# A change to a kernel

A Trainium2 kernel in raw Bass. Each change is traced through the code before it is run; then its result is given, and at the end why.

## The inputs

From the reference program:

~~~python
kernel_name = 'mk_seq_preln_d2_jaxref_r4_3c6320'
~~~

The reference program's inputs, by name, type and shape:

~~~text
L0_attn_x: float32 [16, 512, 256]
L0_attn_Wq: float32 [256, 256]
L0_attn_bq: float32 [256]
L0_attn_Wk: float32 [256, 256]
L0_attn_Wv: float32 [256, 256]
L0_attn_bv: float32 [256]
L0_attn_Wo: float32 [256, 256]
L0_attn_bo: float32 [256]
L0_ffn_w1_w: float32 [1024, 256]
L0_ffn_w1_s: float32 [1024]
L0_ffn_w2_w: float32 [1024, 256]
L0_ffn_w2_s: float32 [1024]
L0_ffn_h1_w: float32 [1024, 1024]
L0_ffn_h1_s: float32 [1024]
L0_ffn_h2_w: float32 [1024, 1024]
L0_ffn_h2_s: float32 [1024]
L0_ffn_w3_w: float32 [256, 1024]
L0_ffn_w3_s: float32 [256]
L1_attn_w_q: float32 [256, 256]
L1_attn_b_q: float32 [256]
L1_attn_w_k: float32 [256, 256]
L1_attn_b_k: float32 [256]
L1_attn_w_v: float32 [256, 256]
L1_attn_b_v: float32 [256]
L1_attn_w_out: float32 [256, 256]
L1_attn_b_out: float32 [256]
L1_ffn_weight: float32 [256, 256]
L1_ffn_aux_weight1: float32 [256, 256]
L1_ffn_aux_weight2: float32 [256, 256]
L1_ffn_bias: float32 [256]
~~~

## The kernel

This version passes the check below. Parts that the changes do not touch are left out, as marked.

~~~python
from collections import namedtuple
from contextlib import ExitStack
import numpy as np
import concourse.bass as bass
from concourse import mybir
F32 = mybir.dt.float32
F32R = mybir.dt.float32r
U16 = mybir.dt.uint16
I32 = mybir.dt.int32
ALU = mybir.AluOpType
ACT = mybir.ActivationFunctionType
AX = mybir.AxisListType
P = 128
D = 256
KD = D // P
HID = 1024
KH = HID // P
S = 512
NB = S // P
T = 16
HEAD = 16
HT = S // 2
HB = HT // P
PAIRS = KH // 2
SLOTS = 4
WHOLES = 2
RING = 4
EPS = 1e-5
LOOK = 2048
SQUARED = 768
SQ = 32
STATS = {"ln_stats": 3, "ln_pow": 1}
ADDS = {
# ... lines 34 to 48 left out
    "DNO": {"xn_ready": NB},
    "T": {"turned": 1, "xt_hi_ready": 2, "xt_lo_ready": 2},
    "AKV": {"att_fill": 1, "k_silu": 1, "phik_ready": 1},
    "AQ": {"att_fill": 2, "phiq_hi": 2, "phiq_ready": 2},
# ... lines 53 to 71 left out
RING_OF = {"": "att_fill", "a": "att_fill", "n": "att_fill", "c": "att_fill", "d": "ffn_fill"}
NOT_SEMAPHORES = {"ffn_fill", "att_fill", "a_tile"}
LATE = "ln_stats ln_pow xn_ready key_bias bias_added turned xt_hi_ready xt_lo_ready v_hi_ready z_hi_ready row_max exp_bias prob_hi_ready inverse tanh_done out_ready".split()
def own_name(name, who):
    return "late_" + name if who == "d" and name in LATE else name
def added(step):
    kind, number, who = step
    adds = ADDS[f"{kind}{number}" if kind in ("FOLD", "TAKE") else kind]
    return {RING_OF[who] if name == "att_fill" else own_name(name, who): n for name, n in adds.items()}
def steps_from(plan):
    steps = []
    for word in plan.split():
        who, _, name = word.rpartition(":")
        kind = name.rstrip("0123456789")
        digits = name[len(kind):]
        steps.append((kind, int(digits) if digits else 0, who))
    return steps
PLAN = steps_from("""
# ... lines 90 to 93 left out
def only(*whose):
    return [s for s in PLAN if s[2] in whose]
CHECKED = ["w12", "h1", "h2", "w3"]
def total(steps):
    out = {}
    for s in steps:
        for name, n in added(s).items():
            out[name] = out.get(name, 0) + n
    return out
LOOKS = [2 * KD * HID // LOOK, KH * HID // LOOK, KH * HID // LOOK, KH * D // LOOK]
Own = namedtuple("Own", "ring own xn turned xt qz kv_b values prob_t cq sm")
class Counts:
    def __init__(self, start, rate=None, it=None):
        self.now, self.rate, self.it = dict(start), rate or {}, it
        self.seen = {}
    def value(self, name, k=0):
        v = self.now.get(name, 0) + k
        r = self.rate.get(name, 0)
        return v if self.it is None or not r else self.it * r + v
    def bank(self, ring, k):
        v = self.now.get(ring, 0) + k
        n, r = v // RING + 1, self.rate.get(ring, 0) // RING
        return v % RING, (n if self.it is None or not r else self.it * r + n)
    def ago(self, ring, kind, j, late=False):
        return self.seen[kind, j, late].get(ring, 0) - self.now.get(ring, 0)
    def ahead(self, step):
        self.seen[step[0], step[1], step[2] == "d"] = dict(self.now)
        for name, n in added(step).items():
            self.now[name] = self.now.get(name, 0) + n
    def copy(self):
        other = Counts(self.now, self.rate, self.it)
        other.seen = dict(self.seen)
        return other
STAGE_OF = {"AST": "A", "BST": "B", "CST": "C", "DST": "C"}
def stage_of(step):
    return "E" if step[2] == "d" else STAGE_OF[step[0]]
def before(value):
    return None if isinstance(value, int) and value <= 1 else value - 1
PROLOGUE = steps_from("""
    a:AST a:ANO a:AB PREP a:T a:AKV0 SCALE a:AKV1 a:AKV2 a:AKV3 a:AS a:AQ a:AM LOOK00 a:AO
    n:BST0 LOOK01 n:BNO0 n:BT0 CHECK0""")
FIRST = steps_from("""
# ... lines 136 to 138 left out
BODY = PLAN
END = steps_from("""
# ... lines 141 to 144 left out
def order_from(plan):
    return [(steps_from(word.rstrip("ab"))[0], word[len(word.rstrip("ab")):]) for word in plan.split()]
PE_ORDERS = {
# ... lines 148 to 151 left out
DVE_ORDERS = {
# ... lines 153 to 156 left out
ACT_ORDERS = {
# ... lines 158 to 161 left out
POOL_ORDERS = {
# ... lines 163 to 166 left out
def build(nc, a):
    with ExitStack() as ctx:
        def sb(name, shape, dt=F32):
            return ctx.enter_context(nc.sbuf_tensor(name, shape, dt))
        def sem(name):
            return ctx.enter_context(nc.semaphore(name))
        banks = {r: [ctx.enter_context(nc.psum_tensor(f"{r}_{b}", [P, 512], F32)) for b in range(RING)]
# ... lines 174 to 181 left out
        def hi_lo(name, shape):
            return [sb(f"{name}_{part}", shape, F32R) for part in ("hi", "lo")]
# ... lines 184 to 210 left out
        xn = sb("xn", [P, NB, D])
        silu_q = xn[:].rearrange("p (k b) d -> p k (b d)", k=KD)
        xt = hi_lo("xt", [P, KD, S])
        qz_hi = sb("qz_hi", [P, KD, S], F32R)
        turned_at = -(-nc.sbuf_base // 32) * 32
        qz = [qz_hi, sb("qz_lo", [P, KD, S], F32R)]
        turned = nc.alloc_sbuf_tensor_at("turned", [P, KD, S], F32, offset=turned_at)
        kv_b = sb("kv_b", [P, NB, D])
        m_parts = sb("m_parts", [P, 2, KD, D], F32R)
# ... lines 220 to 242 left out
        def late(name, shape, at, dt=F32R):
            return nc.alloc_sbuf_tensor_at(f"late_{name}", shape, dt, offset=late_at + 4 * at)
        late_xn = late("xn", [P, NB, D], 0, F32)
        late_kv_b = late("kv_b", [P, NB, D], NB * D, F32)
        late_xt, late_qz, late_values = ([late(f"{name}_{part}", shape, (2 + 2 * n + k) * NB * D)
                                          for k, part in enumerate(("hi", "lo"))]
                                         for n, (name, shape) in enumerate((("xt", [P, KD, S]), ("qz", [P, KD, S]),
                                                                            ("values", [P, NB, D]))))
        late_turned = late("turned", [P, KD, S], 5 * NB * D, F32)
        late_prob_t = [late(f"prob_t_{part}", [P, NB, P], 8 * NB * D + n * NB * P) for n, part in enumerate(("hi", "lo"))]
        early = Own("att_fill", "", xn, turned, xt, qz, kv_b, values, prob_t, cq, sm)
        own_of = {"a": early, "c": early, "": early, "n": early,
                  "d": Own("ffn_fill", "late_", late_xn, late_turned, late_xt, late_qz, late_kv_b, late_values, late_prob_t, late_cq, late_sm)}
# ... lines 256 to 277 left out
        phases.append(dict(start))
        def steps_of(part, steps, counts, slots, order):
            at = {}
            for step in steps:
                at.setdefault(step, []).append(counts.copy())
                counts.ahead(step)
            for step, piece in order or [(step, "") for step in steps]:
                here = at[step][0] if piece == "a" else at[step].pop(0)
                if piece:
                    part(step, here, slots, piece)
                else:
                    part(step, here, slots)
        def walk_first(part, orders):
            beginning = Counts(phases[0])
            steps_of(part, PROLOGUE, beginning, {"a": 0, "n": 0}, None)
            steps_of(part, FIRST, beginning, {"": 0, "a": 1, "n": 1}, orders["FIRST"])
        def walk_rest(part, orders):
            straight = Counts(phases[2])
            for it in range(T - 2):
                straight.seen = {}
                steps_of(part, BODY, straight, {"c": it % SLOTS, "": (it + 1) % SLOTS,
                                                "a": (it + 2) % SLOTS, "n": (it + 2) % SLOTS}, orders["BODY"])
            straight.seen = {}
            steps_of(part, END, straight, {"c": (T - 2) % SLOTS, "": (T - 1) % SLOTS, "d": (T - 1) % SLOTS}, orders["END"])
        def walk_rest_looped(eng, part, orders):
            with nc.Fori(0, T - 2, engines=[eng.engine], hint_back_edge=True) as it:
                steps_of(part, BODY, Counts(phases[2], rate, it),
                         {"c": eng.snap(it % SLOTS), "": eng.snap((it + 1) % SLOTS),
                          "a": eng.snap((it + 2) % SLOTS), "n": eng.snap((it + 2) % SLOTS)}, orders["BODY"])
            steps_of(part, END, Counts(phases[3]), {"c": (T - 2) % SLOTS, "": (T - 1) % SLOTS, "d": (T - 1) % SLOTS},
                     orders["END"])
        def walk(part, orders):
            walk_first(part, orders)
            walk_rest(part, orders)
        def wait(eng, which, value):
            if value is not None and not (isinstance(value, int) and value <= 0):
                eng.wait_ge(which, value)
        def wait_apart(eng, which, value):
            if isinstance(value, int):
                eng.wait_ge(which, value)
            else:
                register = eng.to_reg(value)
                eng.wait_ge(consts, 7)
                eng.wait_ge(which, register)
        def to_fill(eng, c, ring, k):
            b, n = c.bank(ring, k)
            wait(eng, taken[ring][b], before(n))
            return banks[ring][b], full[ring][b]
        def filled(eng, c, ring, k):
            b, n = c.bank(ring, k)
            eng.wait_ge(full[ring][b], n)
            return banks[ring][b], taken[ring][b]
        def wait_taken(eng, c, ring, k):
            b, n = c.bank(ring, k)
            eng.wait_ge(taken[ring][b], n)
        two = lambda bank: bank[:].rearrange("p (a n) -> p a n", a=2)
        four = lambda bank: bank[:].rearrange("p (a n) -> p a n", a=4)
        def landed(j):
            return w_loaded[j // 10][j % 10 * 2 // LOOKS[j // 10]]
        def low_halves(j):
            halves = checked[j // 10].bitcast(U16).rearrange("p (n h) -> p n h", h=2)[:, :, 0]
            piece = halves[:, j % 10 * LOOK:(j % 10 + 1) * LOOK]
            return piece[:, :SQUARED], piece[:, SQUARED:]
        row2 = lambda row: row[:, None, :].broadcast_to([P, 2, D])
        block = ctx.enter_context(nc.Block())
        x_in = a["L0_attn_x"].rearrange("t (b p) d -> t p b d", p=P)
        x_out = a["out"].rearrange("t (b p) d -> t p b d", p=P)
        def km(name):
            return a[name].rearrange("(k p) n -> p k n", p=P)
        @block.sync
        def _(sp):
            sp.dma_start(x[:, 0], x_in[0]).then_inc(x_loaded[0], 16)
            sp.dma_start(raw_wkv[:, :, 0:D], km("wk0T")).then_inc(a_loaded, 16)
            sp.dma_start(raw_wkv[:, :, D:2 * D], km("wv0T")).then_inc(a_loaded, 16)
            sp.dma_start(raw_wq, km("wq0T")).then_inc(a_loaded, 16)
            sp.dma_start(wo[:], km("wo0T")).then_inc(a_loaded, 16)
            sp.dma_start(rows[:, 0:5, :], a["rows"][None].broadcast_to([P, 5, D])).then_inc(small_loaded, 16)
            sp.dma_start(cols[:], a["cols"]).then_inc(small_loaded, 16)
            sp.dma_start(scales[:], a["scales"]).then_inc(small_loaded, 16)
            def bounce(layer, *names):
                for name in names:
                    sp.dma_start(a["scratch_" + name], a[name]).then_inc(w_bounced[layer], 16)
            def land(layer, half, name, tile):
                k = tile.shape[1]
                sp.dma_start(tile.bitcast(F32), a["scratch_" + name].rearrange("(k p) n -> p k n", p=P)[:, :k]
                             if half == 0 else
                             a["scratch_" + name].rearrange("(k p) n -> p k n", p=P)[:, -k:])\
                  .then_inc(w_loaded[layer][half], 16)
            bounce(0, "w1T", "w2T")
            sp.dma_start(x[:, 1], x_in[1]).then_inc(x_loaded[1], 16)
            for tile, name in ((raw_f, "wfT"), (raw_a1, "L1_ffn_aux_weight1"), (raw_q, "L1_attn_w_q"),
                               (raw_k, "L1_attn_w_k"), (raw_v, "L1_attn_w_v"), (raw_out, "woutT"),
                               (raw_a2, "L1_ffn_aux_weight2")):
                sp.dma_start(tile, km(name)).then_inc(c_loaded, 16)
            sp.wait_ge(w_bounced[0], 16 * 2)
            land(0, 0, "w1T", w12[:, 0])
            land(0, 1, "w2T", w12[:, 1])
            bounce(1, "h1T")
            bounce(3, "w3T")
            sp.wait_ge(w_bounced[1], 16)
            land(1, 0, "h1T", h1[:, :KH // 2])
            land(1, 1, "h1T", h1[:, KH // 2:])
            bounce(2, "h2T")
            sp.wait_ge(w_bounced[3], 16)
            land(3, 0, "w3T", w3[:])
            sp.wait_ge(w_bounced[2], 16)
            land(2, 0, "h2T", h2[:, :KH // 2])
            land(2, 1, "h2T", h2[:, KH // 2:])
            c = Counts(phases[0])
            for step in PROLOGUE + FIRST:
                if step[:2] == ("FOLD", 1):
                    wait_taken(sp, c, "att_fill", 0)
                    wait_taken(sp, c, "att_fill", 1)
                c.ahead(step)
            for t in range(2, SLOTS):
                sp.dma_start(x[:, t], x_in[t]).then_inc(x_loaded[t], 16)
            for t in range(T - SLOTS):
                sp.wait_ge(s["out_ready"], t + 1)
                sp.dma_start(x_out[t], x[:, t % SLOTS]).then_inc(x_stored, 16)
                sp.wait_ge(x_stored, 16 * t + 16)
                sp.dma_start(x[:, t % SLOTS], x_in[t + SLOTS]).then_inc(x_loaded[t % SLOTS], 16)
            for t in range(T - SLOTS, T):
                if t == T - 1:
                    sp.wait_ge(s["late_out_ready"], 1)
                else:
                    sp.wait_ge(s["out_ready"], t + 1)
                sp.dma_start(x_out[t], x[:, t % SLOTS]).then_inc(x_stored, 16)
            sp.wait_ge(x_stored, 16 * T)
        @block.gpsimd
        def _(pool):
            pool.memset(ident[:], 0.0).then_inc(consts, 1)
            pool.memset(head_mask[:], 1.0).then_inc(consts, 1)
            pool.memset(ones[:], 1.0).then_inc(consts, 1)
            pool.memset(minus_half[:], -0.5).then_inc(consts, 1)
            pool.wait_ge(consts, 4)
            pool.affine_select(out=ident[:], in_=ident[:], compare_op=ALU.not_equal, fill=1.0, base=0,
                               pattern=[[-1, P]], channel_multiplier=1).then_inc(consts, 1)
            hm = head_mask[:].rearrange("p (g r) -> p g r", r=HEAD)
            pool.affine_select(out=hm, in_=hm, compare_op=ALU.is_ge, fill=0.0, base=0,
                               pattern=[[-HEAD, P // HEAD], [0, HEAD]], channel_multiplier=1).then_inc(consts, 1)
            pool.wait_ge(consts, 6)
            pool.affine_select(out=hm, in_=hm, compare_op=ALU.is_ge, fill=0.0, base=HEAD - 1,
                               pattern=[[HEAD, P // HEAD], [0, HEAD]], channel_multiplier=-1).then_inc(consts, 1)
            def add_bias(c, own, xs, bias_row):
                pool.wait_ge(small_loaded, 16 * 3)
                wait_apart(pool, s[own.own + "xn_ready"], c.value(own.own + "xn_ready"))
                for b in range(0, NB, 2):
                    last = pool.tensor_tensor(xs[:, b:b + 2, :], xs[:, b:b + 2, :], row2(bias_row), ALU.add)
                last.then_inc(s[own.own + "bias_added"], 1)
            def inverse_deviation(c, own, stage, nb):
                wait_apart(pool, s[own.own + "ln_stats"], c.value(own.own + "ln_stats", 3))
                pool.tensor_tensor(rstd_of[stage][:, :nb], var_eps_of[stage][:, :nb], minus_half[:, :nb], ALU.pow)\
                    .then_inc(s[own.own + "ln_pow"], 1)
            def part(step, c, slots):
                kind, j, who = step
                own = own_of[who]
                if kind in STAGE_OF:
                    inverse_deviation(c, own, stage_of(step), HB if kind == "BST" else NB)
                elif kind in ("AB", "CB"):
                    add_bias(c, own, x[:, slots[who]], bo_row if kind == "AB" else bout_row)
                elif kind == "U":
                    n = c.now.get("ffn_ready", 0)
                    pool.wait_ge(s["hi_ready"], c.value("hi_ready", 1))
                    blocks = slice(2 * j, 2 * j + 2)
                    pool.tensor_tensor(act_lo[0][:, blocks], whole[:, n % WHOLES], act_hi[0][:, blocks].bitcast(F32),
                                       ALU.subtract).then_inc(s["ffn_ready"], 1)
                elif kind == "CF":
                    for g in range(2):
                        wait_apart(pool, s[own.own + "tanh_done"], c.value(own.own + "tanh_done", g + 1))
                        xs = x[:, slots[who], 2 * g:2 * g + 2, :]
                        last = pool.tensor_tensor(xs, xs, own.kv_b[:, 2 * g:2 * g + 2, :], ALU.add)
                    last.then_inc(s[own.own + "out_ready"], 1)
            walk(part, POOL_ORDERS)
        @block.vector
        def _(dve):
            def statistics(c, own, xs, stage, nb):
                mv = mv_of[stage]
                for b in range(nb):
                    last = dve.bn_stats(st[:, b, :], xs[:, b, :])
                last.then_inc(s[own.own + "ln_stats"], 1)
                wait_apart(dve, s[own.own + "ln_stats"], c.value(own.own + "ln_stats", 1))
                for b in range(nb):
                    last = dve.bn_aggr(mv[:, b, :], st[:, b, :])
                last.then_inc(s[own.own + "ln_stats"], 1)
                dve.wait_ge(s[own.own + "ln_stats"], c.value(own.own + "ln_stats", 2))
                dve.tensor_scalar(var_eps_of[stage][:, :nb], mv[:, :nb, 1], EPS, None, ALU.add)\
                   .then_inc(s[own.own + "ln_stats"], 1)
            def normalise(c, own, xs, out, stage, nb):
                dve.wait_ge(s[own.own + "ln_pow"], c.value(own.own + "ln_pow"))
                for b in range(nb):
                    dve.tensor_scalar(out[:, b, :], xs[:, b, :], mv_of[stage][:, b, 0:1],
                                      rstd_of[stage][:, b:b + 1], ALU.subtract, ALU.mult).then_inc(s[own.own + "xn_ready"], 1)
            def part(step, c, slots):
                kind, j, who = step
                own = own_of[who]
                if kind == "AST":
                    n = c.value("a_tile")
                    dve.wait_ge(x_loaded[n % SLOTS], 16 * (n // SLOTS + 1))
                    statistics(c, own, x[:, slots[who]], "A", NB)
                elif kind == "CST":
                    wait_apart(dve, s["b_done"], c.value("b_done"))
                    statistics(c, own, x[:, slots[who]], stage_of(step), NB)
                elif kind in ("ANO", "CNO", "DNO"):
                    normalise(c, own, x[:, slots[who]], own.xn, "A" if kind == "ANO" else "E" if who == "d" else "C", NB)
                elif kind == "CQ":
                    dve.wait_ge(s[own.own + "xn_ready"], c.value(own.own + "xn_ready"))
                    for b in range(NB):
                        last = dve.tensor_tensor_reduce(own.kv_b[:, b, :], own.xn[:, b, :], u_row, 1.0, 0.0,
                                                        ALU.mult, ALU.add, own.cq[:, 0, b:b + 1])
                    last.then_inc(s[own.own + "key_bias"], 1)
                    dve.wait_ge(s[own.own + "key_bias"], c.value(own.own + "key_bias", 1))
                    dve.tensor_scalar(own.cq[:, 1, :], own.cq[:, 0, :], z_bias[:, KD:KD + 1], None, ALU.add)\
                       .then_inc(s[own.own + "key_bias"], 1)
                elif kind == "DST":
                    b, n = c.bank(own.ring, c.ago(own.ring, "CO", NB - 1, who == "d"))
                    wait_apart(dve, taken[own.ring][b], n)
                    statistics(c, own, x[:, slots[who]], stage_of(step), NB)
                elif kind == "BST":
                    xs = x[:, slots[who]]
                    if j == 0:
                        b, n = c.bank("att_fill", c.ago("att_fill", "AO", 0) + 1)
                        wait_apart(dve, taken["att_fill"][b], n)
                    statistics(c, own, xs[:, HB * j:HB * j + HB], "B", HB)
                elif kind == "BNO":
                    normalise(c, own, x[:, slots[who], HB * j:HB * j + HB], xn_b, "B", HB)
                elif kind == "T":
                    norm = "ANO" if who == "a" else "DNO" if ("DNO", 0, who == "d") in c.seen else "CNO"
                    dve.wait_ge(s[own.own + "xn_ready"],
                                c.value(own.own + "xn_ready", c.ago(own.own + "xn_ready", norm, 0, who == "d") + NB))
                    for there in range(0, P, SQ):
                        for here in range(0, P, SQ):
                            into = own.turned[there:there + SQ].rearrange("p k (b n) -> p b k n", b=NB)
                            last = dve.transpose(into[:, :, :, here:here + SQ],
                                                 own.xn[here:here + SQ].rearrange("p b (k n) -> p b k n", k=KD)
                                                 [:, :, :, there:there + SQ])
                    last.then_inc(s[own.own + "turned"], 1)
                    for k in range(KD):
                        dve.wait_ge(s[own.own + "xt_hi_ready"], c.value(own.own + "xt_hi_ready", k + 1))
                        dve.tensor_tensor(own.xt[1][:, k, :], own.turned[:, k, :], own.xt[0][:, k, :].bitcast(F32),
                                          ALU.subtract).then_inc(s[own.own + "xt_lo_ready"], 1)
                elif kind == "BT":
                    bank, out = filled(dve, c, "ffn_fill", 0)
                    dve.wait_ge(s["bt_hi"], c.value("bt_hi", 1))
                    dve.tensor_tensor(half_lo[:], two(bank), half_hi[:].bitcast(F32), ALU.subtract).then_inc(out, 1)
                elif kind == "U":
                    n = c.now.get("ffn_ready", 0)
                    wait_taken(dve, c, "ffn_fill", 0)
                    bank, out = filled(dve, c, "ffn_fill", 1)
                    wait(dve, s["ffn_ready"], c.value("ffn_ready", 1 - WHOLES))
                    for o in range(2):
                        last = dve.scalar_tensor_tensor(whole[:, n % WHOLES, o, :], two(bank)[:, o, :],
                                                        scales[:, 1, 2 * j + o:2 * j + o + 1],
                                                        gated[:, j % 2, o, :], ALU.mult, ALU.mult)
                    last.then_inc(out, 1)
                    wait_taken(dve, c, "ffn_fill", 1)
                    dve.tensor_copy(act_hi[0][:, 2 * j:2 * j + 2], whole[:, n % WHOLES]).then_inc(s["hi_ready"], 1)
                elif kind in ("G", "H"):
                    n, dst, blocks = c.now.get("ffn_ready", 0), 1 if kind == "G" else 0, slice(2 * j, 2 * j + 2)
                    wait_taken(dve, c, "ffn_fill", 0)
                    dve.tensor_copy(act_hi[dst][:, blocks], whole[:, n % WHOLES]).then_inc(s["hi_ready"], 1)
                    dve.wait_ge(s["hi_ready"], c.value("hi_ready", 1))
                    dve.tensor_tensor(act_lo[dst][:, blocks], whole[:, n % WHOLES], act_hi[dst][:, blocks].bitcast(F32),
                                      ALU.subtract).then_inc(s["ffn_ready"], 1)
                elif kind == "W":
                    bank, out = filled(dve, c, "ffn_fill", 0)
                    dve.tensor_tensor(w_tmp[:], two(bank), row2(s3_row), ALU.mult).then_inc(out, 1)
                    wait_taken(dve, c, "ffn_fill", 0)
                    xs = x[:, slots[who], HB * j:HB * j + HB, :]
                    dve.tensor_tensor(xs, xs, w_tmp[:], ALU.add).then_inc(s["b_done"], 1)
                elif kind == "AKV":
                    if j == 0 and c.it is None:
                        dve.wait_ge(small_loaded, 16 * 3)
                    if j == 0:
                        wait(dve, s[own.own + "out_ready"], c.value(own.own + "out_ready"))
                    dve.wait_ge(s["k_silu"], c.value("k_silu", 1))
                    bank, out = filled(dve, c, "att_fill", 0)
                    dve.tensor_tensor(kv_b[:, j, :], bank[:, D:2 * D], bv_row, ALU.add).then_inc(out, 1)
                    dve.tensor_scalar(xn[:, j, :], xn[:, j, :], 1.0, None, ALU.add).then_inc(s["phik_ready"], 1)
                elif kind == "AQ":
                    for k in range(KD):
                        wait_taken(dve, c, "att_fill", k)
                        dve.tensor_scalar(qz[0][:, k, :], silu_q[:, k, :], 1.0, None, ALU.add)\
                           .then_inc(s["phiq_hi"], 1)
                        dve.wait_ge(s["phiq_hi"], c.value("phiq_hi", k + 1))
                        dve.scalar_tensor_tensor(qz[1][:, k, :], silu_q[:, k, :], 1.0, qz[0][:, k, :].bitcast(F32),
                                                 ALU.add, ALU.subtract).then_inc(s["phiq_ready"], 1)
                elif kind == "SCALE":
                    dve.tensor_scalar(scaled_bq[:], cols[:, 0, :], HEAD ** -0.25, None, ALU.mult).then_inc(wide, 1)
                elif kind == "AS":
                    if c.it is None:
                        dve.wait_ge(consts, 7)
                    bank, out = filled(dve, c, "att_fill", 0)
                    dve.tensor_tensor(kv[:], four(bank)[:, 0:2, :], head_mask[:, None, :].broadcast_to([P, 2, P]),
                                      ALU.mult).then_inc(out, 1)
                elif kind == "AM":
                    bank, out = filled(dve, c, "att_fill", 0)
                    dve.wait_ge(s["m_hi_ready"], c.value("m_hi_ready", 1))
                    dve.tensor_tensor(m_sb[1], two(bank), m_sb[0].bitcast(F32), ALU.subtract).then_inc(out, 1)
                elif kind == "CZ":
                    for k in range(KD):
                        bank, out = filled(dve, c, own.ring, k)
                        dve.wait_ge(s[own.own + "z_hi_ready"], c.value(own.own + "z_hi_ready", k + 1))
                        dve.scalar_tensor_tensor(own.qz[1][:, k, :], bank[:], z_bias[:, k:k + 1],
                                                 own.qz[0][:, k, :].bitcast(F32), ALU.add, ALU.subtract).then_inc(out, 1)
                elif kind == "AO":
                    dve.wait_ge(s[own.own + "bias_added"], c.value(own.own + "bias_added"))
                    for g in range(2):
                        bank, out = filled(dve, c, "att_fill", g)
                        xs = x[:, slots[who], 2 * g:2 * g + 2, :]
                        dve.tensor_tensor(xs, two(bank), xs, ALU.add).then_inc(out, 1)
                elif kind == "CV":
                    for g in range(2):
                        bank, out = filled(dve, c, own.ring, g)
                        dve.wait_ge(s[own.own + "v_hi_ready"], c.value(own.own + "v_hi_ready", g + 1))
                        blocks = slice(2 * g, 2 * g + 2)
                        dve.tensor_tensor(own.values[1][:, blocks, :], two(bank), own.values[0][:, blocks, :].bitcast(F32),
                                          ALU.subtract).then_inc(out, 1)
                elif kind == "CP":
                    bank, out = filled(dve, c, own.ring, 0)
                    dve.wait_ge(s[own.own + "prob_hi_ready"], c.value(own.own + "prob_hi_ready", 1))
                    dve.tensor_tensor(own.prob_t[1][:], four(bank), own.prob_t[0][:].bitcast(F32), ALU.subtract)\
                       .then_inc(out, 1)
                elif kind == "CS":
                    bank, _ = filled(dve, c, own.ring, 0)
                    q = slice(j, j + 1)
                    dve.tensor_reduce(own.sm[:, 0, q], bank[:], AX.X, ALU.max).then_inc(s[own.own + "row_max"], 1)
                    dve.wait_ge(s[own.own + "row_max"], c.value(own.own + "row_max", 1))
                    dve.scalar_tensor_tensor(own.sm[:, 1, q], own.sm[:, 0, q], own.cq[:, 1, q], own.cq[:, 1, q],
                                             ALU.add, ALU.subtract).then_inc(s[own.own + "row_max"], 1)
                    dve.wait_ge(s[own.own + "row_max"], c.value(own.own + "row_max", 2))
                    dve.tensor_scalar(own.sm[:, 2, q], own.sm[:, 1, q], -float(D) ** -0.5, None, ALU.mult)\
                       .then_inc(s[own.own + "exp_bias"], 1)
                elif kind == "CO":
                    q = slice(j, j + 1)
                    bank, out = filled(dve, c, own.ring, 0)
                    dve.reciprocal(own.sm[:, 4, q], own.sm[:, 3, q]).then_inc(s[own.own + "inverse"], 1)
                    dve.wait_ge(s[own.own + "inverse"], c.value(own.own + "inverse", 1))
                    dve.wait_ge(s[own.own + "bias_added"], c.value(own.own + "bias_added"))
                    xs = x[:, slots[who], j, :]
                    dve.scalar_tensor_tensor(xs, bank[:, 0:D], own.sm[:, 4, q], xs, ALU.mult, ALU.add).then_inc(out, 1)
                elif kind == "CF":
                    for g in range(2):
                        bank, out = filled(dve, c, own.ring, g)
                        dve.tensor_tensor(own.kv_b[:, 2 * g:2 * g + 2, :], two(bank), row2(fb_row), ALU.add).then_inc(out, 1)
                elif kind == "PREP":
                    for n, (whole_w, parts_w) in enumerate(((raw_wkv, wkv), (raw_wq, wq))):
                        dve.wait_ge(s["split_hi"], n + 1)
                        dve.tensor_tensor(parts_w[1][:], whole_w, parts_w[0][:].bitcast(F32), ALU.subtract)\
                           .then_inc(s["split_lo"], 1)
                elif kind == "WIDE":
                    for k in range(KD):
                        dve.tensor_scalar(bk_wide[:, k, :], ones[:], cols[:, 2, k:k + 1], None, ALU.mult)\
                           .then_inc(wide, 1)
                        dve.tensor_scalar(bv_wide[:, k, :], ones[:], cols[:, 3, k:k + 1], None, ALU.mult)\
                           .then_inc(wide, 1)
                elif kind == "TAKE":
                    first = c.ago("att_fill", "FOLD", j)
                    def take_split(k, dst, nth):
                        bank, out = filled(dve, c, "att_fill", first + k)
                        dve.tensor_copy(dst[0][:], two(bank)).then_inc(s["fold_hi"], 1)
                        dve.wait_ge(s["fold_hi"], nth)
                        dve.tensor_tensor(dst[1][:], two(bank), dst[0][:].bitcast(F32), ALU.subtract).then_inc(out, 1)
                    if j == 0:
                        bank, out = filled(dve, c, "att_fill", first)
                        dve.tensor_copy(t1, two(bank)).then_inc(out, 1)
                        take_split(1, wz, 1)
                        take_split(2, wvo, 2)
                    else:
                        bank, out = filled(dve, c, "att_fill", first)
                        dve.tensor_copy(z_bias[:], bank[:, 0:KD + 1]).then_inc(out, 1)
                        bank, out = filled(dve, c, "att_fill", first + 1)
                        dve.tensor_copy(u_row, two(bank)[:, 1, :])
                        dve.tensor_tensor(bout_row, two(bank)[:, 0, :], bout_row, ALU.add).then_inc(out, 1)
                        take_split(2, wf, 3)
                elif kind == "LOOK":
                    dve.wait_ge(landed(j), 16)
                    dve.tensor_reduce(lowsum[:, j // 10, 2 * (j % 10):2 * (j % 10) + 1], low_halves(j)[1],
                                      AX.X, ALU.max).then_inc(s["look_max"], 1)
                elif kind == "CHECK":
                    bank, out = filled(dve, c, "att_fill", 0)
                    dve.tensor_reduce(flag[:, j:j + 1], bank[:, 0:2 * LOOKS[j]], AX.X, ALU.add).then_inc(out, 1)
                    if j == len(CHECKED) - 1:
                        wait_taken(dve, c, "att_fill", 0)
                        dve.tensor_reduce(flag[:, 4:5], flag[:, 0:4], AX.X, ALU.add).then_inc(all_checked, 1)
            walk(part, DVE_ORDERS)
        @block.scalar
        def _(act):
            def part(step, c, slots):
                kind, j, who = step
                own = own_of[who]
                if kind == "T":
                    act.wait_ge(s[own.own + "turned"], c.value(own.own + "turned", 1))
                    for k in range(KD):
                        act.activation(own.xt[0][:, k, :], own.turned[:, k, :], ACT.Copy)\
                           .then_inc(s[own.own + "xt_hi_ready"], 1)
                elif kind == "BT":
                    bank, _ = filled(act, c, "ffn_fill", 0)
# ... lines 675 to 683 left out
                elif kind in ("G", "H"):
                    n = c.now.get("ffn_ready", 0)
                    act.wait_ge(s["ffn_ready"], c.value("ffn_ready", 1 - WHOLES))
                    bank, out = filled(act, c, "ffn_fill", 0)
                    layer = 2 if kind == "G" else 3
                    for o in range(2):
                        last = act.activation(whole[:, n % WHOLES, o, :], two(bank)[:, o, :], ACT.Gelu,
# ... lines 691 to 729 left out
                elif kind == "LOOK":
                    act.wait_ge(landed(j), 16)
                    wait(act, s["look_sum"], c.value("look_sum"))
                    act.activation(early_squares[:] if j < 20 else late_squares[:, :SQUARED], low_halves(j)[0], ACT.Square,
                                   accum_out=lowsum[:, j // 10, 2 * (j % 10) + 1:2 * (j % 10) + 2])\
                       .then_inc(s["look_sum"], 1)
# ... lines 736 to 741 left out
        def _(pe):
            flags = {}
            plain = {"form": None}
            def product(out, pairs):
                for n, (lhsT, rhs) in enumerate(pairs):
                    last = pe.matmul(out, lhsT, rhs, start=n == 0, stop=n == len(pairs) - 1)
                return last
            def pairs3(lhsT, rhs):
                return [(lhsT[0], rhs[0]), (lhsT[0], rhs[1]), (lhsT[1], rhs[0])]
            def product3(out, blocks):
                return product(out, [pair for lhsT, rhs in blocks for pair in pairs3(lhsT, rhs)])
            def of(parts, *index):
                return [part[(slice(None), *index)] for part in parts]
            def ffn_products(c, layer, emit):
                if plain["form"] is not None:
                    emit(plain["form"])
                    return
                if layer not in flags:
                    wait_taken(pe, c, "att_fill", c.ago("att_fill", "CHECK", layer))
                    flags[layer] = pe.value_load(flag[0:1, layer:layer + 1].bitcast(I32))
                with pe.If(flags[layer] != 0):
                    emit(lambda ap: ap.bitcast(F32))
                with pe.Else():
                    emit(lambda ap: ap)
            def halves(piece, n):
                return range(n // 2 if piece == "b" else 0, n // 2 if piece == "a" else n)
            def begun(c, ring, piece):
                if piece != "b":
                    return to_fill(pe, c, ring, 0)
                b, _ = c.bank(ring, 0)
                return banks[ring][b], full[ring][b]
            def hidden(c, layer, weights, src, j, piece):
                bank, done = begun(c, "ffn_fill", piece)
                def emit(view):
                    for k in halves(piece, KH):
                        if j == 0 and k % 2 == 0:
                            pe.wait_ge(s["ffn_ready"], c.value("ffn_ready", k // 2 + 1 - PAIRS))
                        for o in range(2):
                            w = weights[:, k, (2 * j + o) * P:(2 * j + o + 1) * P]
                            for half, moving in enumerate((act_hi[src], act_lo[src])):
                                last = pe.matmul(two(bank)[:, o, :], view(w), view(moving[:, k, :]),
                                                 start=k == 0 and o == 0 and half == 0,
                                                 stop=k == KH - 1 and half == 1, skip_group_check=True)
                    if piece != "a":
                        last.then_inc(done, 1)
                ffn_products(c, layer, emit)
            def part(step, c, slots, piece=""):
                kind, j, who = step
                own = own_of[who]
                if kind == "BT":
# ... lines 792 to 798 left out
                elif kind == "U":
                    if j == 0 and piece != "b":
                        wait_taken(pe, c, "ffn_fill", -1 if c.it is None and c.now["ffn_fill"] == 1 else -2)
                    def emit(view):
                        for which in halves(piece, 2):
                            bank, done = to_fill(pe, c, "ffn_fill", which)
                            for o in range(2):
                                cols_o = slice((2 * j + o) * P, (2 * j + o + 1) * P)
                                last = product(two(bank)[:, o, :],
                                               [(view(w12[:, which, k, cols_o]), view(moving[:, k, :]))
                                                for k in range(KD) for moving in (half_hi, half_lo)])
                            last.then_inc(done, 1)
# ... lines 811 to 817 left out
                    def emit(view):
                        for k in halves(piece, KH):
                            if k % 2 == 0:
                                pe.wait_ge(s["ffn_ready"], c.value("ffn_ready", k // 2 + 1 - PAIRS))
                            for b in range(HB):
                                for half, part_of in enumerate((act_hi[0], act_lo[0])):
                                    last = pe.matmul(two(bank)[:, b, :], view(part_of[:, k, b * P:(b + 1) * P]),
                                                     view(w3[:, k, :]), start=k == 0 and b == 0 and half == 0,
                                                     stop=k == KH - 1 and half == 1, skip_group_check=True)
                        if piece != "a":
                            last.then_inc(done, 1)
                    ffn_products(c, 3, emit)
                elif kind == "AKV":
                    if j == 0:
                        pe.wait_ge(s["xt_lo_ready"], c.value("xt_lo_ready"))
                        if c.it is None:
                            pe.wait_ge(s["split_lo"], 1)
                    bank, done = to_fill(pe, c, "att_fill", 0)
                    tok = slice(j * P, (j + 1) * P)
                    product3(bank[:], [(of(xt, k, tok), of(wkv, k, slice(None))) for k in range(KD)])\
                        .then_inc(done, 1)
                elif kind == "AQ":
                    if c.it is None and piece != "b":
                        pe.wait_ge(s["split_lo"], 2)
                    for o in halves(piece, KD):
                        bank, done = to_fill(pe, c, "att_fill", o)
                        out_o = slice(o * P, (o + 1) * P)
                        product3(bank[:], [(of(wq, k, out_o), of(xt, k, slice(None))) for k in range(KD)])\
                            .then_inc(done, 1)
                elif kind == "AS":
# ... lines 848 to 870 left out
                elif kind == "CV":
                    pe.wait_ge(s[own.own + "xt_lo_ready"], c.value(own.own + "xt_lo_ready"))
                    for g in halves(piece, 2):
                        bank, done = to_fill(pe, c, own.ring, g)
                        for b in range(2):
                            tok = slice((2 * g + b) * P, (2 * g + b + 1) * P)
                            last = product3(two(bank)[:, b, :],
                                            [(of(own.xt, k, tok), of(wvo, k, slice(None))) for k in range(KD)])
                        last.then_inc(done, 1)
                elif kind == "CZ":
                    for o in halves(piece, KD):
                        bank, done = to_fill(pe, c, own.ring, o)
                        out_o = slice(o * P, (o + 1) * P)
                        product3(bank[:], [(of(wz, k, out_o), of(own.xt, k, slice(None))) for k in range(KD)])\
                            .then_inc(done, 1)
                elif kind == "CS":
# ... lines 887 to 890 left out
                    tok = slice(j * P, (j + 1) * P)
                    product3(bank[:], [(of(own.qz, k, tok), of(own.xt, k, slice(None))) for k in range(KD)])\
                        .then_inc(done, 1)
                elif kind == "CP":
# ... lines 895 to 908 left out
                elif kind == "CF":
                    pe.wait_ge(s[own.own + "xt_lo_ready"], c.value(own.own + "xt_lo_ready"))
                    for g in halves(piece, 2):
                        bank, done = to_fill(pe, c, own.ring, g)
                        for b in range(2):
                            tok = slice((2 * g + b) * P, (2 * g + b + 1) * P)
                            last = product3(two(bank)[:, b, :],
                                            [(of(own.xt, k, tok), of(wf, k, slice(None))) for k in range(KD)])
                        last.then_inc(done, 1)
                elif kind == "FOLD" and j == 0:
# ... lines 919 to 957 left out
def kernel(**inputs):
    import concourse.bacc as bacc
    from concourse.bass_utils import run_bass_kernel_spmd
    def t(name):
        return np.ascontiguousarray(np.asarray(inputs[name]).T)
    def columns(*names):
        return np.ascontiguousarray(np.stack([np.asarray(inputs[name]).reshape(-1, P).T for name in names], axis=1))
# ... lines 965 to 978 left out
    for name, array in given.items():
        arrays["in_" + name] = array
        args[name] = nc.dram_tensor("in_" + name, array.shape, F32, kind="ExternalInput").ap()
    for name in ("w1T", "w2T", "h1T", "h2T", "w3T"):
        args["scratch_" + name] = nc.dram_tensor("scratch_" + name, given[name].shape, F32, kind="Internal").ap()
    args["out"] = nc.dram_tensor("out_0", (T, S, D), F32, kind="ExternalOutput").ap()
# ... lines 985 to 988 left out
~~~

## The check

Each version is built for the chip and then run in the instruction-level simulator with its race detector on. The run must end, and the outputs must be finite and agree with the reference within bounds. A version can fail by a data race, a semaphore race, a deadlock, NaN or inf, wrong values, a read of memory that it has not written, or a refusal by the build. The simulator fills memory that was never written with NaN and refuses most reads of bytes that still belong to an earlier tile.

## Change 1, to the kernel above

~~~diff
--- before.py
+++ after.py
@@ -441,6 +441,11 @@
                     blocks = slice(2 * j, 2 * j + 2)
                     pool.tensor_tensor(act_lo[0][:, blocks], whole[:, n % WHOLES], act_hi[0][:, blocks].bitcast(F32),
                                        ALU.subtract).then_inc(s["ffn_ready"], 1)
+                elif kind == "T":
+                    for k in range(KD):
+                        wait_apart(pool, s[own.own + "xt_hi_ready"], c.value(own.own + "xt_hi_ready", k + 1))
+                        pool.tensor_tensor(own.xt[1][:, k, :], own.turned[:, k, :], own.xt[0][:, k, :].bitcast(F32),
+                                           ALU.subtract).then_inc(s[own.own + "xt_lo_ready"], 1)
                 elif kind == "CF":
                     for g in range(2):
                         wait_apart(pool, s[own.own + "tanh_done"], c.value(own.own + "tanh_done", g + 1))
@@ -450,10 +455,12 @@
             walk(part, POOL_ORDERS)
         @block.vector
         def _(dve):
-            def statistics(c, own, xs, stage, nb):
+            def statistics(c, own, xs, stage, nb, share=""):
                 mv = mv_of[stage]
-                for b in range(nb):
+                for b in range(nb // 2 if share == "b" else 0, nb // 2 if share == "a" else nb):
                     last = dve.bn_stats(st[:, b, :], xs[:, b, :])
+                if share == "a":
+                    return
                 last.then_inc(s[own.own + "ln_stats"], 1)
                 wait_apart(dve, s[own.own + "ln_stats"], c.value(own.own + "ln_stats", 1))
                 for b in range(nb):
@@ -467,16 +474,16 @@
                 for b in range(nb):
                     dve.tensor_scalar(out[:, b, :], xs[:, b, :], mv_of[stage][:, b, 0:1],
                                       rstd_of[stage][:, b:b + 1], ALU.subtract, ALU.mult).then_inc(s[own.own + "xn_ready"], 1)
-            def part(step, c, slots):
+            def part(step, c, slots, share=""):
                 kind, j, who = step
                 own = own_of[who]
                 if kind == "AST":
                     n = c.value("a_tile")
                     dve.wait_ge(x_loaded[n % SLOTS], 16 * (n // SLOTS + 1))
-                    statistics(c, own, x[:, slots[who]], "A", NB)
+                    statistics(c, own, x[:, slots[who]], "A", NB, share)
                 elif kind == "CST":
                     wait_apart(dve, s["b_done"], c.value("b_done"))
-                    statistics(c, own, x[:, slots[who]], stage_of(step), NB)
+                    statistics(c, own, x[:, slots[who]], stage_of(step), NB, share)
                 elif kind in ("ANO", "CNO", "DNO"):
                     normalise(c, own, x[:, slots[who]], own.xn, "A" if kind == "ANO" else "E" if who == "d" else "C", NB)
                 elif kind == "CQ":
@@ -491,7 +498,7 @@
                 elif kind == "DST":
                     b, n = c.bank(own.ring, c.ago(own.ring, "CO", NB - 1, who == "d"))
                     wait_apart(dve, taken[own.ring][b], n)
-                    statistics(c, own, x[:, slots[who]], stage_of(step), NB)
+                    statistics(c, own, x[:, slots[who]], stage_of(step), NB, share)
                 elif kind == "BST":
                     xs = x[:, slots[who]]
                     if j == 0:
@@ -504,17 +511,15 @@
                     norm = "ANO" if who == "a" else "DNO" if ("DNO", 0, who == "d") in c.seen else "CNO"
                     dve.wait_ge(s[own.own + "xn_ready"],
                                 c.value(own.own + "xn_ready", c.ago(own.own + "xn_ready", norm, 0, who == "d") + NB))
-                    for there in range(0, P, SQ):
+                    wait(dve, s[own.own + "xt_lo_ready"], c.value(own.own + "xt_lo_ready"))
+                    for there in range(P // 2 if share == "b" else 0, P // 2 if share == "a" else P, SQ):
                         for here in range(0, P, SQ):
                             into = own.turned[there:there + SQ].rearrange("p k (b n) -> p b k n", b=NB)
                             last = dve.transpose(into[:, :, :, here:here + SQ],
                                                  own.xn[here:here + SQ].rearrange("p b (k n) -> p b k n", k=KD)
                                                  [:, :, :, there:there + SQ])
-                    last.then_inc(s[own.own + "turned"], 1)
-                    for k in range(KD):
-                        dve.wait_ge(s[own.own + "xt_hi_ready"], c.value(own.own + "xt_hi_ready", k + 1))
-                        dve.tensor_tensor(own.xt[1][:, k, :], own.turned[:, k, :], own.xt[0][:, k, :].bitcast(F32),
-                                          ALU.subtract).then_inc(s[own.own + "xt_lo_ready"], 1)
+                    if share != "a":
+                        last.then_inc(s[own.own + "turned"], 1)
                 elif kind == "BT":
                     bank, out = filled(dve, c, "ffn_fill", 0)
                     dve.wait_ge(s["bt_hi"], c.value("bt_hi", 1))
~~~

### Trace

1. The diff, hunk by hunk.
- Hunk 1 (pool `part`): new branch `kind == "T"`. It waits on `xt_hi_ready`, reads `own.turned` and `own.xt[0]`, writes `own.xt[1]` and increments `xt_lo_ready`, for k = 0, 1.
- Hunk 2 (`statistics`): new argument `share`, which splits the `bn_stats` loop and returns early for "a". It touches `st` and `ln_stats`.
- Hunk 3 (vector `part`): new argument `share`, passed on for AST and CST.
- Hunk 4: `share` passed on for DST.
- Hunk 5 (vector T): new wait on `xt_lo_ready`, the `there` range split by `share`, the `turned` increment made conditional, and the subtract loop removed together with its waits on `xt_hi_ready`.

2. Is `share` ever non-empty? `steps_of` calls `part(step, here, slots, piece)` only `if piece:`. The vector `part` of the passing version takes three arguments, so `DVE_ORDERS` can hold no pieces, and the diff does not touch it. With `share == ""` the ranges are `range(0, nb)` and `range(0, P, SQ)`, and `turned` is still incremented. Hunks 2 to 4 therefore emit the same instructions as before.

3. Does the pool reach the new branch? `for step, piece in order or [(step, "") for step in steps]`. The PROLOGUE is walked with order `None`, so `a:T` is emitted on the pool, after `a:AST` and `a:AB`. FIRST, BODY and END use `orders["FIRST"]` and so on, taken from `POOL_ORDERS`. Its lines 163 to 166 are left out, and so are the plans. Four lines fit three keys and a closing brace. The diff changes none of them. Two cases remain: the entries are empty or list T steps, or they list only steps that the pool had work for.

4. Prologue counts, taken relative to `phases[0]`, with 0 assumed at the start.
- DVE ANO brings `xn_ready` to 4. T waits for `xn_ready >= 4`.
- The new wait has value `c.value("xt_lo_ready") = 0`, and `wait` skips integers `<= 0`.
- 16 transposes follow, and the last makes `turned` 1.
- ACT: `act.wait_ge(turned, 1)`, then two copies, so `xt_hi_ready` goes 1, 2.
- Pool: `wait_apart` on 1, subtract, `xt_lo_ready` 1; wait on 2, subtract, 2.
- PE AKV0: `pe.wait_ge(s["xt_lo_ready"], c.value("xt_lo_ready"))` needs 2, which matches `"xt_lo_ready": 2` in ADDS.
The counts close for this T.

5. Is the pool's read of `turned` ordered? The chain is transposes → `turned` → ACT copy k → `xt_hi_ready` k+1 → pool subtract k. Both inputs are written before the pool's wait passes. `wait_apart` gets an integer, because `walk_rest` uses `Counts(phases[2])` with no `it`, so it is a plain `wait_ge`.

6. Operand legality. All three operands are in SBUF, so the PSUM ban on GpSimd does not apply. The output is an `F32R` tile and the second input is `.bitcast(F32)`. The Trainium skill does not say whether GpSimd may write float32r in a compute instruction. The printed U branch on the same engine, `pool.tensor_tensor(act_lo[0][:, blocks], whole..., act_hi[0]....bitcast(F32), ALU.subtract)`, has the same form, although the allocation of `act_lo` is left out. Shapes are [128, 512] on all three. A refusal by the build is unlikely.

7. Later T steps if the pool's order omits them. The subtract has been removed from the vector engine, so only the pool increments `xt_lo_ready`. `counts.ahead(step)` runs over `steps`, not over `order`, so every T still adds 2 to the expected value. After the prologue the semaphore would stay at 2. FIRST has `"a": 1`, so it carries the second tile's T. The PE's wait at that tile's AKV0 would need 4. The DVE's new wait at the third T would also need 4. Neither would ever pass, and the result is a deadlock on every schedule. Whether the order omits T cannot be read from the printed lines. An order entry for a kind with no branch was harmless, so T entries were possible but had no purpose on the pool.

8. Later T steps if the pool does emit them: what did the removed block order? The vector queue stalled on `xt_hi_ready` (2, 4, ...) inside T, so all later vector work followed ACT's reads of `turned`. Those reads and the subtract's reads now run off the vector queue.
- Next write of `turned` by transposes: the new `wait(dve, xt_lo_ready, c.value(...))` needs 2 at the second T and 4 at the third. This covers the pool's reads and, through `xt_hi_ready`, ACT's reads.
- That value counts only earlier T steps of the same owner, so it forms no cycle with its own T.

9. The alias of `turned`. `turned_at` is `nc.sbuf_base` rounded up to 32, read just before `sb("qz_lo", ...)`, and `turned` is placed at that offset. So `turned` shares its 4 KiB per partition with `qz[1]`. For the late set, `late_turned` at `5 * NB * D` equals `late_qz` lo at `(2 + 2*1 + 1) * NB * D`.
- Writers of `qz[1]` on the DVE are AQ and CZ. AQ first does `wait_taken(dve, c, "att_fill", k)`, and CZ does `filled(...)`.
- Both banks come from PE products that read `xt`. The PE queue passed `xt_lo_ready` at AKV0 for AQ. For CZ it passed at CV if CV comes first; CZ has no wait of its own, and the order is left out.
- In the prologue, AQ follows AKV0, so the write to `qz[1]` follows the pool's reads.
The alias closes where the order is printed.

10. The pool's write of `xt[1]` against the PE's earlier reads. The write now comes later than ACT's write of `xt[0]`, which comes after the transposes. Whatever placed the transposes and ACT's copy after the previous tile's products also places the pool's write after them, since `pairs3` reads `xt[0]` and `xt[1]` in the same groups.

11. Neighbours on the pool queue, if T is emitted in plan order. The pool blocks at T until the DVE has transposed. The DVE follows `DVE_ORDERS`, which may place a later-planned step before T. A `normalise` waiting on `ln_pow`, or a U waiting on `ffn_ready`, could then need a pool instruction that is queued behind T. That would also be a cycle, but the orders are left out, so it is possible only. In the prologue all engines walk plan order: AST, AB, T, then BST0, with no cycle.

12. Weighing. The prologue T is sound in counts, order and operands. The printed diff removes the only producer of `xt_lo_ready` from the vector engine. It moves the producer to an engine whose walk outside the prologue is driven by `POOL_ORDERS`, and that table is unchanged. The `share` arguments likewise have no order that uses them. If T is not listed, the hang of step 7 is certain at the second tile. If it is walked in plan order, the cycle of step 11 is possible; otherwise the version passes, with the riskiest access, the rewrite of `turned`, closed by the new wait. No race was found ahead of these. The forecast is a deadlock on `xt_lo_ready`.

Verdict before the run: it deadlocks (chance of passing: 27 in 100).

### Result

The version failed with a data race.

~~~text
RaceCondition: Single-core race (core 0)
WRITE(xn) without proper synchronization with prior op READ(xn) which is DVE instruction #334, but this WRITE is only synchronized with DVE instructions through #332.
Prior Instruction I-1562 : DVE StreamTranspose wait:S[xt_lo_ready]>=6 out=[dt.float32@turned_50_set:[[1024, 32], [128, 4], [512, 2], [1, 32]]] in=[dt.float32@xn_set:[[1024, 32], [128, 8], [1, 32]]] 
Current Instruction I-1579 : DVE TensorScalarPtr wait:S[ln_pow]>=9 out=[dt.float32@xn_set:[[1024, 128], [1, 256]]] in=[dt.float32@x_set+2048:[[4096, 128], [1, 256]], dt.float32@mv_A_set:[[8, 128], [1, 1]], dt.float32@rstd_A_set:[[4, 128], [1, 1]]] op0=AluOpType.subtract reverse0=False op1=AluOpType.mult reverse1=False apply_transpose=False is_tensor_scalar_addr=False is_scalar_tensor_tensor=False is_tensor_tensor_scan=False negate_second_output=False  update:S[xn_ready]++1
~~~

## Trying a fix

No step of the trace found this fault; step 8 followed `turned`, not `xn`. The prior operation, I-1562, is DVE instruction #334: a transpose of step T that reads `xn`, carrying the wait for `xt_lo_ready` >= 6. The current operation, I-1579, is a `normalise` write of `xn` at stage A, likely a later tile's ANO. Its wait for `ln_pow` >= 9 leaves the DVE synchronized only through #332. The removed waits on `xt_hi_ready` at the end of T supplied the missing order: last transpose, `turned`, ACT copy, `xt_hi_ready`, DVE. Queue order alone does not finish the reads. The repair must make the DVE see its own transposes complete before any later `xn` write. A wait on `turned` inside T does so for every owner and both tile sets, and leaves the subtract on the pool.

~~~diff
--- before.py
+++ after.py
@@ -521,4 +521,5 @@
                     if share != "a":
                         last.then_inc(s[own.own + "turned"], 1)
+                        dve.wait_ge(s[own.own + "turned"], c.value(own.own + "turned", 1))
                 elif kind == "BT":
                     bank, out = filled(dve, c, "ffn_fill", 0)
~~~

`ADDS` gives T one increment of `turned`, and the new wait asks for the value before T plus one, the same count as ACT's. The increment precedes the wait on the same queue and depends on no other engine, so no cycle arises. Reaching `xt_lo_ready` >= 6 shows that the pool walks later T steps. The remaining risk is a hidden fault further on: a pool-order cycle, or a reuse of `qz[1]` or late memory that relied on the removed waits. Chance of passing: 83 in 100.

The patched version passed the check.

The run confirms that the wait on `turned` closes the race; the patched version was not run on a chip. It cures the fault and keeps the subtract on the pool. It also holds back later vector work that does not write `xn` until the transposes are complete. A wait on `turned` at the front of `normalise` might also serve; it rests on the writers of `xn` in the left-out lines being ordered some other way. The forecast says the increment "depends on no other engine". That is false: from the second T on, the transposes that must complete before it wait for the pool's `xt_lo_ready`. That count takes only earlier T steps, so the new wait still makes no cycle with its own T. No order uses `share` "a" or "b", so that part is untested.

## Why change 1 failed

The rule comes from the message: on the vector engine, the race detector does not take queue order alone as placing a write after an earlier read of the same bytes. A semaphore wait or an explicit drain must show that the read is complete.

In the passing kernel ScalarE's `act.wait_ge(s[own.own + "turned"], ...)` stood between the last transpose and the copies that T's closing waits counted, so all later vector work followed the transposes. The wait that the change added stands before them. The statistics behind `ln_pow` likely precede this T in the left-out vector order.

Harm on a chip is unclear. The Trainium skill, VectorE: DVE Perf Modes, measures stale data for a same-engine read after write; this case is a write after a read.

The trace in hindsight. Step 8 asked "what did the removed block order?" and answered only for `turned`: "all later vector work followed ACT's reads of `turned`". The same chain also proved the transposes' reads of `own.xn` complete. No step listed the later writers of `xn`; `normalise` shows a single wait, on `ln_pow`. Step 12's "No race was found ahead of these" rests on that gap.

Steps 7 and 12 built the forecast on the left-out `POOL_ORDERS`. The message shows a transpose issued behind a count that takes three earlier T steps, so the pool emitted T beyond the prologue. Step 7's "deadlock on every schedule" is tied to an order that omits T, a case that did not arise. What was false is step 12's forecast of a deadlock, and its "otherwise the version passes" for the remaining case. The patched version keeps the pool branch and ran to the end, so it has neither that hang nor the cycle of step 11.

To carry over. When work moves off an engine and takes a wait with it, follow that wait back through its chain and list every earlier access on the same engine that it proved complete, reads included. Then check that each later writer of those buffers, and each later reader of what was written there, follows a wait or an explicit drain that covers those accesses, its own or an earlier one on the queue.
